# A change to a kernel

A Trainium2 kernel in Tile for eight cores. Each change is traced through the code before it is run; then its result is given, and at the end why.

## The inputs

From the reference program:

~~~python
kernel_name = 'mk_conv_seq_d2_conv_nchw256_492b0d'
~~~

The reference program's inputs, by name, type and shape, before any split over the cores:

~~~text
x: bfloat16 [16, 256, 32, 32]
L0_conv_w_qkv: bfloat16 [768, 256]
L0_conv_w_proj: bfloat16 [256, 256]
L0_conv_b_proj: bfloat16 [256]
L0_conv_g1: bfloat16 [256]
L0_conv_beta1: bfloat16 [256]
L0_conv_g2: bfloat16 [256]
L0_conv_beta2: bfloat16 [256]
L0_conv_w1: bfloat16 [1024, 256]
L0_conv_b1: bfloat16 [1024]
L0_conv_w2: bfloat16 [256, 1024]
L0_conv_b2: bfloat16 [256]
L1_conv_wf: bfloat16 [32, 256]
L1_conv_bf: bfloat16 [32]
L1_conv_wg: bfloat16 [32, 256]
L1_conv_bg: bfloat16 [32]
L1_conv_wh: bfloat16 [32, 256]
L1_conv_bh: bfloat16 [32]
L1_conv_wv: bfloat16 [256, 32]
L1_conv_bv: bfloat16 [256]
L1_conv_gamma: bfloat16 [1]
~~~

## The kernel

This version passes the check below. Lines that stand in the diff are not repeated here, as marked.

~~~python
from concourse import mybir
from concourse.masks import make_identity
from concourse.kernels.custom_comms.mesh import tile_mesh_allgather_device
F32 = mybir.dt.float32
F32R = mybir.dt.float32r
F16 = mybir.dt.float16
BF16 = mybir.dt.bfloat16
AF = mybir.ActivationFunctionType
OP = mybir.AluOpType
AX = mybir.AxisListType
SHIFT = 32.0
SCALE = 32.0 ** -0.5
def input_shard_spec():
    return {"x": (("core_a", "core_b", "hbm"), None, None, None)}
def kernel(tc, ins, outs):
    nc = tc.nc
    nc.scalar.preload_act_table_set("natural_log_exp_and_others")
    with (
        tc.sbuf_pool(name="const", bufs=1) as cp,
        tc.sbuf_pool(name="end", bufs=1) as ep,
        tc.psum_pool(name="ps", bufs=1) as pp,
    ):
# ... lines 23 to 29 stand in the diff
    for _ in g:
        pass
class Feed:
    def __init__(self, *gens):
        self.gens = list(gens)
    def step(self, n=1):
        for _ in range(n):
            while self.gens:
                try:
                    next(self.gens[0])
                    break
                except StopIteration:
                    self.gens.pop(0)
    def drain(self):
        while self.gens:
            self.step()
class Kernel:
    def __init__(self, tc, nc, ins, outs, cp, wp, pp):
        self.tc, self.nc, self.ins, self.out = tc, nc, ins, outs[0]
# ... lines 49 to 55 stand in the diff
        return self.wp.tile(shape, dt, name=tag, tag=tag, bufs=bufs)
    def ps_s(self):
# ... lines 58 to 67 stand in the diff
        drain(self.stats(0))
        self.wqkv([0, 2])
        drain(self.qk(0, 0))
# ... lines 71 to 94 stand in the diff
        na = wt("y", [128, 2048], BF16, 2)
        nc_ = wt("y", [128, 2048], BF16, 2)
        nb = wt("hr", [128, 4096], BF16, 1)
        def part(t, a, b, c):
            return t[:, a : a + b * c].rearrange("p (b c) -> p b c", b=b)
        self.wq_n = part(na, 0, 6, 256)
        self.wp_n = part(na, 1536, 2, 256)
        gb = part(nc_, 0, 4, 256)
        self.w1_n = part(nb, 0, 8, 256)
        self.w2_n = part(nb, 2048, 2, 1024)
        self.g1b, self.be1b, self.g2b, self.be2b = (gb[:, j, :] for j in range(4))
        self.x = [ct("x%d" % i, [128, 2, 1024], BF16) for i in range(2)]
        for k in range(2):
            nc.sync.dma_start(
                self.x[0][:, k, :], ins["x"][0, 128 * k : 128 * k + 128, :, :].rearrange("p a b -> p (a b)")
            )
        nc.scalar.dma_start(self.g1b, ins["L0_conv_g1"][:].partition_broadcast(128))
        for j in (0, 2, 4):
            nc.scalar.dma_start(
                self.wq_n[:, j : j + 2, :],
                ins["L0_conv_w_qkv"][128 * j : 128 * j + 256, :].rearrange("(j p) c -> p j c", p=128),
            )
        for t, n in ((self.be1b, "beta1"), (self.g2b, "g2"), (self.be2b, "beta2")):
            nc.sync.dma_start(t, ins["L0_conv_" + n][:].partition_broadcast(128))
        for k in range(2):
            nc.sync.dma_start(
                self.x[1][:, k, :], ins["x"][1, 128 * k : 128 * k + 128, :, :].rearrange("p a b -> p (a b)")
            )
        nc.sync.dma_start(self.wp_n, ins["L0_conv_w_proj"][:, :].rearrange("(j p) c -> p j c", p=128))
        nc.sync.dma_start(self.w1_n, ins["L0_conv_w1"][:, :].rearrange("(j p) c -> p j c", p=128))
        nc.sync.dma_start(self.w2_n, ins["L0_conv_w2"][:, :].rearrange("(j p) c -> p j c", p=128))
        self.wfgh_n = ct("wfgh_n", [32, 3, 256], BF16)
        for j, n in enumerate("fgh"):
            nc.sync.dma_start(self.wfgh_n[:, j, :], ins["L1_conv_w" + n][:, :])
        self.wv_n = ct("wv_n", [128, 2, 32], BF16)
        nc.sync.dma_start(self.wv_n[:], ins["L1_conv_wv"][:, :].rearrange("(j p) c -> p j c", p=128))
    def consts(self):
        nc, ct, ins = self.nc, self.ct, self.ins
        self.vinit()
        self.id32 = ct("id32", [128, 128], F32)
        make_identity(nc, self.id32[:])
        onesf = ct("onesf", [128, 128], F32)
        nc.vector.memset(onesf[:], 1.0 / 256.0)
        self.ones_b = ct("ones_b", [128, 128], BF16)
        nc.vector.tensor_copy(self.ones_b[:], onesf[:])
        self.ones_r = ct("ones_r", [128, 128], F32R)
        nc.vector.tensor_copy(self.ones_r[:], onesf[:])
        self.one1 = ct("one1", [128, 2], F32)
# ... lines 143 to 157 stand in the diff
        self.wqh = ct("wqh", [128, 2, 768], F16)
        self.wql = ct("wql", [128, 2, 768], F16)
        self.wmean = ct("wmean", [128, 6], F32)
    def wqkv(self, js):
        nc, wt = self.nc, self.wt
        for j in js:
            wg = wt("wg", [128, 256], F32, 2)
            m = self.wmean[:, j : j + 1]
            nc.vector.scalar_tensor_tensor(
                wg[:], self.wq_n[:, j, :], 1.0, self.g1b, op0=OP.mult, op1=OP.mult, accum_out=m
            )
            nc.vector.tensor_scalar(m, m, -1.0 / 256.0, None, op0=OP.mult)
            nc.vector.tensor_scalar(wg[:], wg[:], m, None, op0=OP.add)
            if j not in (2, 3):
                wb = wt("wb", [128, 256], F32, 1)
                nc.vector.scalar_tensor_tensor(
                    wb[:], self.wq_n[:, j, :], 1.0, self.be1b, op0=OP.mult, op1=OP.mult,
                    accum_out=self.bqkv[:, j : j + 1],
                )
            p = self.ps_f()
            for k in range(2):
                nc.tensor.transpose(p[:, 128 * k : 128 * k + 128], wg[:, 128 * k : 128 * k + 128], self.id32[:])
            pv = p[:, 0:256].rearrange("p (k c) -> p k c", k=2)
            cs = slice(128 * j, 128 * j + 128)
            nc.scalar.copy(self.wqh[:, :, cs], pv)
            nc.vector.tensor_tensor(self.wql[:, :, cs], pv, self.wqh[:, :, cs], op=OP.subtract)
    def prep2(self):
        nc, ct, wt = self.nc, self.ct, self.wt
        self.vf = ct("vf", [128, 32], F32)
        nc.vector.tensor_copy(self.vf[:], self.vecs[:])
        self.idb = ct("idb", [128, 128], BF16)
        nc.vector.tensor_copy(self.idb[:], self.id32[:])
        self.idr = ct("idr", [128, 128], F32R)
        nc.vector.tensor_copy(self.idr[:], self.id32[:])
        yield
        self.w1T = ct("w1T", [128, 2, 1024], F16)
        self.b1 = ct("b1", [128, 8], F32)
        m1 = ct("m1", [128, 8], F32)
        for j in range(8):
            wb = wt("wb", [128, 256], F32, 1)
            wg = wt("wg", [128, 256], F32, 2)
            nc.vector.scalar_tensor_tensor(
                wb[:], self.w1_n[:, j, :], 1.0, self.be2b, op0=OP.mult, op1=OP.mult, accum_out=self.b1[:, j : j + 1]
            )
            m = m1[:, j : j + 1]
            nc.vector.scalar_tensor_tensor(
                wg[:], self.w1_n[:, j, :], 1.0, self.g2b, op0=OP.mult, op1=OP.mult, accum_out=m
            )
            nc.vector.tensor_scalar(m, m, -1.0 / 256.0, None, op0=OP.mult)
            nc.vector.tensor_scalar(wg[:], wg[:], m, None, op0=OP.add)
            yield
            p = self.ps_f()
            for k in range(2):
                nc.tensor.transpose(p[:, 128 * k : 128 * k + 128], wg[:, 128 * k : 128 * k + 128], self.id32[:])
            nc.vector.tensor_copy(
                self.w1T[:, :, 128 * j : 128 * j + 128], p[:, 0:256].rearrange("p (k c) -> p k c", k=2)
            )
            yield
        nc.vector.tensor_tensor(self.b1[:], self.b1[:], self.vf[:, 2:10], op=OP.add)
        self.w2T = ct("w2T", [128, 8, 256], BF16)
        yield from self.trans_bf(self.w2_n, 2, 8, self.w2T)
        self.wpT = ct("wpT", [128, 2, 256], F32R)
        yield from self.trans_bf(self.wp_n, 2, 2, self.wpT)
        bv = ct("bv", [128, 2, 2], F32R)
        nc.vector.tensor_copy(bv[:], self.bqkv[:, 4:6].unsqueeze(2).to_broadcast([128, 2, 2]))
        self.bproj = ct("bproj", [128, 2], F32)
        for m in range(2):
            p = self.ps_f()
            for k in range(2):
# ... lines 227 to 233 stand in the diff
            for j in range(3):
                nc.tensor.transpose(
                    p[:, 96 * k + 32 * j : 96 * k + 32 * j + 32],
# ... lines 237 to 244 stand in the diff
        p = self.ps_f()
        for j in range(2):
            nc.tensor.transpose(p[0:32, 128 * j : 128 * j + 128], wvg[:, j, :], self.id32[:])
        self.wvT = ct("wvT", [32, 256], F32R)
        nc.vector.tensor_copy(self.wvT[:], p[0:32, 0:256])
        bh = ct("bh", [32, 2], F32R)
        nc.vector.tensor_copy(bh[:], self.vf[0:32, 16:17].to_broadcast([32, 2]))
        yield
        self.cb = ct("cb", [128, 2], F32)
        for m in range(2):
            p = self.ps_f()
            self.mm(p[:, 0:2], self.wvT[:, 128 * m : 128 * m + 128], bh[:])
            nc.vector.scalar_tensor_tensor(
                self.cb[:, m : m + 1], self.vf[:, 12 + m : 13 + m], self.vf[:, 17:18], p[:, 0:1],
                op0=OP.mult, op1=OP.add,
            )
            yield
    def trans_bf(self, src, nj, nk, dst):
        nc = self.nc
        for k0 in range(0, nk, 4):
            ks = min(4, nk - k0)
            p = self.ps_f(BF16)
            for k in range(ks):
                for j in range(nj):
                    c = 128 * (k * nj + j)
                    nc.tensor.transpose(
                        p[:, c : c + 128], src[:, j, 128 * (k0 + k) : 128 * (k0 + k) + 128], self.idb[:]
                    )
            nc.vector.tensor_copy(
                dst[:, k0 : k0 + ks, :], p[:, 0 : 128 * ks * nj].rearrange("p (k c) -> p k c", k=ks)
# ... lines 275 to 293 stand in the diff
        rs = self.rs[i] = wt("rstd", [128, 1024], F32, 2)
        for n in range(2):
            c = slice(512 * n, 512 * n + 512)
            sq = wt("sqh", [128, 2, 512], F32R, 1)
            for k in range(2):
                if i == 0:
# ... lines 300 to 306 stand in the diff
        x, rs = self.x[i], self.rs[i]
        qd, kd = [], []
        for a in range(2):
            qd.append(wt("qp", [128, 1024], F32R, 5))
            kd.append(wt("kp", [128, 1024], F32R, 5))
            self.q[i, 2 * g + a], self.k[i, 2 * g + a] = qd[a], kd[a]
        kk = wt("t4", [128, 1024], F32R, 4)
        hi = wt("t4", [128, 1024], F32R, 4)
        lo = wt("t4", [128, 1024], F32R, 4)
        t = wt("t4", [128, 1024], F32, 4)
        b = self.bqkv[:, g : g + 1]
        def spread(dst, row, src, eng):
            for a in range(2):
                for h in range(2):
                    p0 = 64 * a + 32 * h
# ... lines 322 to 343 stand in the diff
        for t in self.v:
            nc.gpsimd.memset(t[:].bitcast(F32), 0.0)
            nc.gpsimd.memset(t[:, :, 64:96].bitcast(F32), 1.0)
            nc.gpsimd.memset(t[:, :, 192:224].bitcast(F32), 1.0)
    def vscale(self, i):
        nc = self.nc
        rs = self.rs[i]
        pt = self.ps_f()
        for j in range(8):
            nc.tensor.matmul(
                pt[:, 2 * j : 2 * j + 2], rs[0:1, 128 * j : 128 * j + 128], self.one1[0:1, :], start=True, stop=True
            )
        self.rt = self.wt("rt", [128, 8, 2], F32, 1)
        nc.vector.tensor_copy(self.rt[:], pt[:, 0:16].rearrange("p (j c) -> p j c", j=8))
# ... lines 358 to 458 stand in the diff
        c = slice(512 * n, 512 * n + 512)
# ... lines 460 to 572 stand in the diff
        nc = self.nc
        ev = self.wt("ev", [128, 8, 2048], BF16, 1)
        for i in range(2):
            tile_mesh_allgather_device(
                self.tc, ev[:], self.ob[i][:].rearrange("p m n -> p (m n)"), "R p f -> S p R f",
                replica_groups=[list(range(8))],
            )
            for r in range(8):
                nc.sync.dma_start(
                    self.out[2 * r + i, :, :, :].rearrange("(m p) a b -> p m (a b)", p=128),
                    ev[:, r, :].rearrange("p (m n) -> p m n", m=2),
                )
~~~

## The check

Each version is built for the chip and then run in the instruction-level simulator with its race detector on. The run must end, and the outputs must be finite and agree with the reference within bounds. A version can fail by a data race, a semaphore race, a deadlock, NaN or inf, wrong values, a read of memory that it has not written, or a refusal by the build. The simulator fills memory that was never written with NaN and refuses most reads of bytes that still belong to an earlier tile. Tile gives a tile its slot at its first write; tiles of one tag take their slots in the order in which the code first writes them, while other ready work may be reordered; a deadlock over slots is found when the kernel is built. The race detector takes semaphore waits and drains, with what follows from them, as order. Queue order serves between TensorE's matmuls and transposes, except in the row-tile case below; on another engine it does not order a compute instruction's write after an earlier compute instruction's read, whatever the distance. It also counts as data races, when nothing orders them, two engines on one PSUM bank and 32-partition quadrant, reads included; two matmuls from different row tiles of one tiling mode into one bank and quadrant; and two Pool instructions in which different Q7 cores both read or both write the same 16 partitions, the cores being counted from each operand's start partition. A wait on an engine's compute instruction covers its earlier compute instructions. Most reads of SBUF or PSUM bytes last written under another tensor's name are refused, padding included.

## Change 1, to the kernel above

~~~diff
--- before.py
+++ after.py
@@ -23,7 +23,8 @@
         k = Kernel(tc, nc, ins, outs, cp, None, pp)
         k.ob = [ep.tile([128, 2, 1024], BF16, name="ob%d" % i) for i in range(2)]
         with tc.sbuf_pool(name="work", bufs=1) as k.wp:
-            k.build()
+            with tc.manual_schedule(engines={mybir.EngineType.PE}):
+                k.build()
         with tc.sbuf_pool(name="gat", bufs=1) as k.wp:
             k.gather()
 def drain(g):
@@ -49,7 +50,9 @@
         self.cp, self.wp, self.pp = cp, wp, pp
         self.q, self.k, self.rs = {}, {}, {}
         self.o, self.y, self.y2 = {}, {}, {}
-        self.fast_tail = False
+        self.fa, self.ga, self.hs = {}, {}, {}
+        self.units, self.wide, self.last = [], False, {}
+        self.count = self.drained = 0
     def ct(self, name, shape, dt):
         return self.cp.tile(shape, dt, name=name)
     def wt(self, tag, shape, dt, bufs):
@@ -58,10 +61,30 @@
         return self.pp.tile([128, 1024], F32, name="s", tag="s", bufs=2)
     def ps_a(self):
         return self.pp.tile([128, 1024], F32, name="acc", tag="acc", bufs=1)
+    def pair(self):
+        if self.wide:
+            t = self.ps_s()
+            return t[:, 0:512], t[:, 512:1024]
+        return self.ps_f()[:], self.ps_f()[:]
     def ps_f(self, dt=F32):
         return self.pp.tile([128, 512 if dt == F32 else 1024], dt, name="f", tag="f", bufs=2)
     def mm(self, out, l, r, start=True, stop=True):
         self.nc.tensor.matmul(out, l, r, start=start, stop=stop)
+    def mmr(self, out, l, r, p, start, stop):
+        key = (out.tensor.name, out.offset // 512)
+        if self.last.get(key, (p, 0))[0] != p and self.last[key][1] >= self.drained:
+            self.nc.tensor.drain()
+            self.drained = self.count
+        self.nc.tensor.matmul(out, l[p : p + 64], r[p : p + 64], start=start, stop=stop)
+        self.last[key] = (p, self.count)
+        self.count += 1
+    def mm2(self, o0, o1, t0, t1, start=True, stop=True):
+        n = len(t0)
+        for ph, (a, b, ta, tb) in enumerate(((o0, o1, t0, t1), (o1, o0, t1, t0))):
+            for j in range(n):
+                first, last = ph == 0 and j == 0 and start, ph == 1 and j == n - 1 and stop
+                for out, (l, r), p in ((a, ta[j], 0), (b, tb[j], 64)):
+                    self.mmr(out, l, r, p, first, last)
     def build(self):
         self.load()
         self.consts()
@@ -71,24 +94,40 @@
         self.wqkv([4, 5])
         self.vscale(0)
         drain(self.vproj(0, 0))
-        feed = Feed(self.rest0(), self.stats(1), self.qk(1, 0), self.prep2(), self.qk(1, 1), self.rest1())
-        feed2 = Feed(self.vproj(1, 3), self.ffn(0, 0), self.ffn(0, 1), self.l1(0))
-        feed3 = Feed(self.ffn(1, 0))
-        units = [(0, pr, qh) for pr in range(4) for qh in range(2)] + [(1, pr, qh) for qh in range(2) for pr in range(4)]
-        self.attention(units, feed, feed2, feed3)
-        feed3.drain()
-        self.fast_tail = True
-        drain(self.ffn(1, 1))
-        drain(self.l1(1))
+        f0 = Feed(self.rest0(), self.stats(1), self.qk(1, 0), self.prep2(), self.qk(1, 1), self.rest1())
+        f1 = Feed(self.vproj(1, 3), self.ffn(0, 0), self.ffn(0, 1), self.l1a(0))
+        f2 = Feed(self.l1c(0), self.ffn(1, 0))
+        with self.tc.manual_schedule(engines={mybir.EngineType.Activation}):
+            for pr in range(4):
+                self.group([(0, pr, 0), (0, pr, 1)])
+            self.group([(1, 0, 0), (1, 1, 0)])
+            self.group([(1, 2, 0), (1, 3, 0)])
+            self.group([(1, 0, 1), (1, 1, 1)])
+            self.group([(1, 2, 1), (1, 3, 1)])
+            n = len(self.units)
+            self.l1units(0, n - 16)
+            self.run({0: (f0, 1), 60: (f0, 99), 70: (f1, 2), n - 18: (f1, 99), n - 6: (f2, 2)})
+            f2.drain()
+            self.wide = True
+            drain(self.ffn(1, 1))
+            drain(self.l1a(1))
+            self.units = []
+            self.l1units(1, 0)
+            self.run({})
+            drain(self.l1c(1))
     def rest0(self):
         for pr in range(1, 4):
             yield from self.vproj(0, pr)
         self.wqkv([1, 3])
         yield
         yield from self.qk(0, 1)
+    def gate(self, n):
+        while self.n < n:
+            yield
     def rest1(self):
         self.vscale(1)
         for pr in range(3):
+            yield from self.gate(16 * pr + 22)
             yield from self.vproj(1, pr)
     def load(self):
         nc, ins, ct, wt = self.nc, self.ins, self.ct, self.wt
@@ -143,15 +182,17 @@
         nc.vector.memset(self.one1[:], 1.0)
         self.vecs = ct("vecs", [128, 32], BF16)
         v = self.vecs
-        nc.vector.memset(v[:], 0.0)
-        def col(c, n, k, p=128):
-            nc.gpsimd.dma_start(v[0:p, c : c + k], ins[n][:].rearrange("(j p) -> p j", p=p))
+        nc.gpsimd.memset(v[:], 0.0)
+        def col(c, n, k, p=128, p0=0):
+            nc.gpsimd.dma_start(v[p0 : p0 + p, c : c + k], ins[n][:].rearrange("(j p) -> p j", p=p))
         col(0, "L0_conv_b_proj", 2)
         col(2, "L0_conv_b1", 8)
         col(10, "L0_conv_b2", 2)
         col(12, "L1_conv_bv", 2)
-        col(14, "L1_conv_bf", 1, 32)
-        col(15, "L1_conv_bg", 1, 32)
+        for p0 in (0, 64):
+            nc.gpsimd.memset(v[p0 + 32 : p0 + 64, 15:16], 1.0)
+            col(14, "L1_conv_bf", 1, 32, p0)
+            col(15, "L1_conv_bg", 1, 32, p0)
         col(16, "L1_conv_bh", 1, 32)
         nc.gpsimd.dma_start(v[:, 17:18], ins["L1_conv_gamma"][:].partition_broadcast(128))
         self.bqkv = ct("bqkv", [128, 6], F32)
@@ -227,7 +268,8 @@
                 self.mm(p[:, 0:2], self.wpT[:, k, 128 * m : 128 * m + 128], bv[:, k, :], k == 0, k == 1)
             nc.vector.tensor_tensor(self.bproj[:, m : m + 1], p[:, 0:1], self.vf[:, m : m + 1], op=OP.add)
             yield
-        self.wfg = ct("wfg", [128, 2, 96], F32R)
+        self.wfg = ct("wfg", [128, 2, 2, 128], F32R)
+        nc.gpsimd.memset(self.wfg[:].bitcast(F32), 0.0)
         self.wh = ct("wh", [128, 2, 32], BF16)
         p = self.ps_f(BF16)
         for k in range(2):
@@ -237,8 +279,10 @@
                     self.wfgh_n[:, j, 128 * k : 128 * k + 128],
                     self.idb[0:32, 0:32],
                 )
-        nc.vector.tensor_copy(self.wfg[:], p[:, 0:192].rearrange("p (k c) -> p k c", k=2))
-        nc.vector.tensor_copy(self.wh[:], self.wfg[:, :, 64:96].bitcast(F32))
+        pv = p[:, 0:192].rearrange("p (k j c) -> p k j c", k=2, j=3)
+        for c in (0, 64):
+            nc.vector.tensor_copy(self.wfg[:, :, :, c : c + 32], pv[:, :, 0:2, :])
+        nc.vector.tensor_copy(self.wh[:], pv[:, :, 2, :])
         yield
         wvg = ct("wvg", [128, 2, 32], F32)
         nc.vector.tensor_scalar(wvg[:], self.wv_n[:], self.vf[:, 17:18], None, op0=OP.mult)
@@ -275,19 +319,19 @@
             )
             yield
     def rstd(self, xr, sq, r):
-        nc, wt = self.nc, self.wt
-        t = wt("lnt", [128, 512], F32, 2)
-        pm = self.ps_f()
-        for k in range(2):
-            self.mm(pm[:], self.ones_b[:], xr[:, k, :], k == 0, k == 1)
-        nc.scalar.activation(t[:], pm[:], AF.Square)
-        pv = self.ps_f()
-        for k in range(2):
-            self.mm(pv[:], self.ones_r[:], sq[:, k, :], k == 0, k == 1)
-        nc.vector.tensor_tensor(t[:], pv[:], t[:], op=OP.subtract)
+        nc = self.nc
+        t = self.wt("lnt", [128, 512], F32, 1)
+        pm, pv = self.pair()
+        self.mm2(
+            pm, pv, [(self.ones_b[:], xr[:, k, :]) for k in range(2)], [(self.ones_r[:], sq[:, k, :]) for k in range(2)]
+        )
+        yield
+        nc.scalar.activation(t[:], pm, AF.Square)
+        nc.vector.tensor_tensor(t[:], pv, t[:], op=OP.subtract)
         nc.vector.tensor_scalar(t[:], t[:], 0.0, 1e-5, op0=OP.max, op1=OP.add)
+        yield
         nc.scalar.activation(t[:], t[:], AF.Ln)
-        nc.scalar.activation(r[:], t[:], AF.Exp, scale=-0.5)
+        nc.scalar.activation(r, t[:], AF.Exp, scale=-0.5)
     def stats(self, i):
         nc, wt = self.nc, self.wt
         x = self.x[i]
@@ -300,7 +344,7 @@
                     nc.scalar.activation(sq[:, k, :], x[:, k, c], AF.Square)
                 else:
                     nc.gpsimd.tensor_tensor(sq[:, k, :], x[:, k, c], x[:, k, c], op=OP.mult)
-            self.rstd(x[:, :, c], sq, rs[:, c])
+            yield from self.rstd(x[:, :, c], sq, rs[:, c])
             yield
     def qk(self, i, g):
         nc, wt = self.nc, self.wt
@@ -322,22 +366,24 @@
                     eng.dma_start(
                         dst[a][64 * h + row : 64 * h + row + 32, :].bitcast(F32), src[p0 : p0 + 32, :].bitcast(F32)
                     )
+        p = self.proj_x(x, 256 + 128 * g)
+        yield
         for n in range(2):
             c = slice(512 * n, 512 * n + 512)
-            p = self.proj_x(x, 256 + 128 * g, n)
-            nc.vector.tensor_tensor(kk[:, c], p[:], rs[:, c], op=OP.mult)
-            yield
+            nc.vector.tensor_tensor(kk[:, c], p[n], rs[:, c], op=OP.mult)
         spread(kd, 0, kk, nc.sync)
         spread(kd, 32, kk, nc.gpsimd)
+        yield
+        p = self.proj_x(x, 128 * g)
+        yield
         for n in range(2):
             c = slice(512 * n, 512 * n + 512)
-            p = self.proj_x(x, 128 * g, n)
-            nc.vector.tensor_tensor(t[:, c], p[:], rs[:, c], op=OP.mult)
+            nc.vector.tensor_tensor(t[:, c], p[n], rs[:, c], op=OP.mult)
             nc.vector.tensor_scalar(hi[:, c], t[:, c], b, None, op0=OP.add)
             nc.vector.scalar_tensor_tensor(lo[:, c], t[:, c], b, hi[:, c].bitcast(F32), op0=OP.add, op1=OP.subtract)
-            yield
         spread(qd, 0, hi, nc.sync)
         spread(qd, 32, lo, nc.gpsimd)
+        yield
     def vinit(self):
         nc = self.nc
         self.v = [self.ct("v%d" % p, [128, 8, 224], F32R) for p in range(4)]
@@ -358,101 +404,147 @@
     def vproj(self, i, pr):
         nc = self.nc
         x = self.x[i]
-        p = self.ps_f()
-        for j in range(8):
-            n = 0
-            for w in (self.wqh, self.wql):
+        p = self.pair()
+        for j in range(4):
+            t = [
+                [
+                    (x[:, k, 512 * n + 128 * j : 512 * n + 128 * j + 128], w[:, k, 512 + 64 * pr : 576 + 64 * pr])
+                    for w in (self.wqh, self.wql) for k in range(2)
+                ]
+                for n in range(2)
+            ]
+            self.mm2(p[0][:, 64 * j : 64 * j + 64], p[1][:, 64 * j : 64 * j + 64], t[0], t[1])
+        yield
+        for n in range(2):
+            pv = p[n][:, 0:256].rearrange("p (j h c) -> p j h c", j=4, h=2)
+            for h in range(2):
+                nc.vector.tensor_tensor(
+                    self.v[pr][:, 4 * n : 4 * n + 4, 128 * h : 128 * h + 32], pv[:, :, h, :],
+                    self.rt[:, 4 * n : 4 * n + 4, 0:1].to_broadcast([128, 4, 32]), op=OP.mult,
+                )
+        yield
+    def proj_x(self, x, c0):
+        p = self.pair()
+        t = [
+            [(w[:, k, c0 : c0 + 128], x[:, k, 512 * n : 512 * n + 512]) for w in (self.wqh, self.wql) for k in range(2)]
+            for n in range(2)
+        ]
+        self.mm2(p[0], p[1], t[0], t[1])
+        return p
+    def group(self, subs):
+        g = {"subs": subs}
+        for kt in range(8):
+            for b in range(2):
+                self.units.append((g, kt, b))
+    def l1units(self, i, at):
+        g = {"l1": i}
+        self.units[at:at] = [(g, kt, None) for kt in range(8)]
+    def scores(self, u):
+        g, kt, b = u
+        t = self.ps_s()
+        ks = slice(128 * kt, 128 * kt + 128)
+        for h in range(2):
+            if b is None:
+                fa, ga = self.fa[g["l1"]], self.ga[g["l1"]]
+                l, r = ga[64 * h : 64 * h + 34, ks], fa[64 * h : 64 * h + 34, 512 * h : 512 * h + 512]
+            else:
+                i, pr, qh = g["subs"][b]
+                l = self.k[i, pr][64 * h : 64 * h + 64, ks]
+                r = self.q[i, pr][64 * h : 64 * h + 64, 512 * qh : 512 * qh + 512]
+            self.mm(t[:, 512 * h : 512 * h + 512], l, r)
+        return t
+    def av(self, g, kt, ps):
+        if kt == 0:
+            if "l1" in g:
+                self.l1acc = g["acc"] = [self.ps_f(), self.ps_f()]
+            else:
+                g["acc"] = self.ps_a()
+        if "l1" in g:
+            a = [t[0:64, :] for t in g["acc"]]
+            hs = self.hs[g["l1"]]
+            t = [(hs[:, kt, :], ps[0][:, 512 * n : 512 * n + 512]) for n in range(2)]
+            self.mm2(a[0], a[1], [t[0]], [t[1]], kt == 0, kt == 7)
+            return
+        a = [g["acc"][:, 512 * n : 512 * n + 512] for n in range(2)]
+        t = []
+        for b in range(2):
+            v = self.v[g["subs"][b][1]]
+            t.append([(v[:, kt, 96 * h : 96 * h + 128], ps[b][:, 512 * h : 512 * h + 512]) for h in range(2)])
+        for ph in range(2):
+            for h in range(2):
+                for b, p in ((ph, 0), (1 - ph, 64)):
+                    l, r = t[b][h]
+                    self.mmr(
+                        a[b], l, r, p,
+                        kt == 0 and ph == 0 and h == 0, kt == 7 and ph == 1 and h == 1,
+                    )
+            if ph == 0:
+                yield
+        if kt == 7:
+            self.later += [self.finish(g)]
+    def av_pieces(self, u, ps):
+        r = self.av(u[0], u[1], ps)
+        return r
+    def run(self, feeds):
+        nc, units = self.nc, self.units
+        self.later = []
+        s = {0: self.scores(units[0])}
+        p, work, feed = {}, [], (None, 0)
+        for n, u in enumerate(units):
+            self.n = n
+            feed = feeds.get(n, feed)
+            if feed[1] == 99:
+                self.n = 999
+                feed[0].drain()
+                feed = (None, 0)
+            if n + 1 < len(units):
+                s[n + 1] = self.scores(units[n + 1])
+            self.pieces(work, 1)
+            l1 = u[2] is None
+            p[n] = self.wt("p", [128, 1024], F32R, 5)
+            if l1:
+                nc.scalar.activation(p[n][:], s.pop(n)[:], AF.Exp)
+                work.append((n, self.av(u[0], u[1], [p.pop(n)]), 1))
+            else:
+                nc.scalar.activation(p[n][:], s.pop(n)[:], AF.Exp, bias=-SHIFT, scale=SCALE)
+                if u[2] == 1:
+                    work.append((n, self.av(u[0], u[1], [p.pop(n - 1), p.pop(n)]), 2))
+            for g in list(self.later):
+                if next(g, 1):
+                    self.later.remove(g)
+            if feed[0] is not None:
+                feed[0].step(feed[1])
+        while work:
+            self.pieces(work, 1)
+        for g in self.later:
+            drain(g)
+    def pieces(self, work, k):
+        if not work:
+            return
+        n, gen, left = work[0]
+        if next(gen, 1):
+            work.pop(0)
+    def finish(self, g):
+        nc, wt = self.nc, self.wt
+        acc = g["acc"]
+        for i, pr, qh in g["subs"]:
+            if (i, 0) not in self.o:
                 for k in range(2):
-                    self.mm(
-                        p[:, 64 * j : 64 * j + 64], x[:, k, 128 * j : 128 * j + 128],
-                        w[:, k, 512 + 64 * pr : 576 + 64 * pr], n == 0, n == 3,
-                    )
-                    n += 1
-            if j == 3:
-                yield
-        pv = p[:].rearrange("p (j h c) -> p j h c", j=8, h=2)
-        for h in range(2):
-            nc.vector.tensor_tensor(
-                self.v[pr][:, :, 128 * h : 128 * h + 32], pv[:, :, h, :],
-                self.rt[:, :, 0:1].to_broadcast([128, 8, 32]), op=OP.mult,
-            )
-        yield
-    def proj_x(self, x, c0, n):
-        p = self.ps_f()
-        c = 0
-        for w in (self.wqh, self.wql):
-            for k in range(2):
-                self.mm(p[:], w[:, k, c0 : c0 + 128], x[:, k, 512 * n : 512 * n + 512], c == 0, c == 3)
-                c += 1
-        return p
-    def attention(self, groups, feed, feed2, feed3):
-        nc, wt = self.nc, self.wt
-        units = [(g, kt) for g in groups for kt in range(8)]
-        s, p, acc = {}, {}, {}
-        def scores(n):
-            (i, pr, qh), kt = units[n]
-            t = s[n] = self.ps_s()
-            for h in range(2):
-                b = 64 * h
-                self.mm(
-                    t[:, 512 * h : 512 * h + 512],
-                    self.k[i, pr][b : b + 64, 128 * kt : 128 * kt + 128],
-                    self.q[i, pr][b : b + 64, 512 * qh : 512 * qh + 512],
-                )
-        def av(n):
-            g, kt = units[n]
-            i, pr, qh = g
-            if kt == 0:
-                acc[g] = self.ps_a()
-            a = acc[g]
-            for h in range(2):
-                for r in range(2):
-                    self.mm(
-                        a[:, 512 * r : 512 * r + 512],
-                        self.v[pr][64 * r : 64 * r + 64, kt, 96 * h : 96 * h + 128],
-                        p[n][64 * r : 64 * r + 64, 512 * h : 512 * h + 512],
-                        kt == 0 and h == 0, kt == 7 and h == 1,
-                    )
-            if kt == 7:
-                self.finish(g, a)
-        scores(0)
-        for n in range(len(units)):
-            if n + 1 < len(units):
-                i1 = units[n + 1][0][0]
-                if i1 == 1 and units[n][0][0] == 0:
-                    feed.drain()
-                scores(n + 1)
-            if n:
-                av(n - 1)
-            p[n] = wt("p", [128, 1024], F32R, 3)
-            nc.scalar.activation(p[n][:], s[n][:], AF.Exp, bias=-SHIFT, scale=SCALE)
-            i = units[n][0][0]
-            if i == 0:
-                feed.step()
-            else:
-                if n > 66:
-                    feed2.step()
-                if n == 96:
-                    feed2.drain()
-                if n > 98:
-                    feed3.step()
-        av(len(units) - 1)
-    def finish(self, g, acc):
-        nc, wt = self.nc, self.wt
-        i, pr, qh = g
-        if (i, 0) not in self.o:
-            for k in range(2):
-                self.o[i, k] = wt("ot", [128, 1024], F32R, 2)
-        t = wt("at", [128, 512], F32, 2)
-        nc.vector.tensor_copy(t[:], acc[:, 0:512])
-        nc.vector.tensor_tensor(t[:], acc[:, 512:1024], t[:], op=OP.add)
-        rl = wt("rl", [128, 512], F32, 2)
+                    self.o[i, k] = wt("ot", [128, 1024], F32R, 2)
+        t = wt("at", [128, 1024], F32, 1)
+        for b in range(2):
+            nc.vector.tensor_copy(t[:, 512 * b : 512 * b + 512], acc[:, 512 * b : 512 * b + 512])
+        nc.vector.tensor_scalar(t[64:128, :], t[64:128, :], 2.0**-62, 2.0**62, op0=OP.max, op1=OP.min)
+        yield
+        yield
+        rl = wt("rl", [128, 1024], F32, 1)
         nc.scalar.activation(rl[64:128, :], t[64:128, :], AF.Ln)
         nc.scalar.activation(rl[0:64, :], rl[64:128, :], AF.Exp, scale=-1.0)
-        b = 64 * (pr % 2)
-        nc.vector.tensor_tensor(
-            self.o[i, pr // 2][b : b + 64, 512 * qh : 512 * qh + 512], t[0:64, :], rl[0:64, :], op=OP.mult
-        )
+        for b, (i, pr, qh) in enumerate(g["subs"]):
+            cs, r0 = slice(512 * b, 512 * b + 512), 64 * (pr % 2)
+            nc.vector.tensor_tensor(
+                self.o[i, pr // 2][r0 : r0 + 64, 512 * qh : 512 * qh + 512], t[0:64, cs], rl[0:64, cs], op=OP.mult
+            )
     def ffn(self, i, n):
         nc, wt = self.nc, self.wt
         x = self.x[i]
@@ -460,113 +552,122 @@
         if n == 0:
             self.y2[i] = wt("y2", [128, 2, 1024], F32R, 1)
         y = wt("y", [128, 2, 512], F32, 2)
-        yr = wt("yr", [128, 2, 512], BF16, 1)
+        yr = wt("yb", [128, 2, 512], BF16, 1)
         sq = wt("sqh", [128, 2, 512], F32R, 1)
+        p = self.pair()
+        t = [[(self.wpT[:, k, 128 * m : 128 * m + 128], self.o[i, k][:, c]) for k in range(2)] for m in range(2)]
+        self.mm2(p[0], p[1], t[0], t[1])
+        yield
         for m in range(2):
-            p = self.ps_f()
-            for k in range(2):
-                self.mm(p[:], self.wpT[:, k, 128 * m : 128 * m + 128], self.o[i, k][:, c], k == 0, k == 1)
             nc.vector.scalar_tensor_tensor(
-                y[:, m, :], p[:], self.bproj[:, m : m + 1], x[:, m, c], op0=OP.add, op1=OP.add
-            )
-            nc.gpsimd.tensor_copy(yr[:, m, :], y[:, m, :])
+                y[:, m, :], p[m], self.bproj[:, m : m + 1], x[:, m, c], op0=OP.add, op1=OP.add
+            )
+            (nc.vector if self.wide else nc.gpsimd).tensor_copy(yr[:, m, :], y[:, m, :])
+        yield
+        for m in range(2):
             nc.scalar.activation(sq[:, m, :], y[:, m, :], AF.Square)
-            yield
+        yield
         rs = wt("rstdh", [128, 512], F32, 1)
-        self.rstd(yr, sq, rs)
-        yh = wt("yh", [128, 2, 512], F16, 1)
+        yield from self.rstd(yr, sq, rs[:])
+        yh = wt("yb", [128, 2, 512], F16, 1)
         for m in range(2):
             nc.vector.tensor_tensor(yh[:, m, :], y[:, m, :], rs[:], op=OP.mult)
         yield
         hr = wt("hr", [128, 8, 512], F16, 1)
-        for f in range(8):
-            p = self.ps_f()
-            for k in range(2):
-                self.mm(p[:], self.w1T[:, k, 128 * f : 128 * f + 128], yh[:, k, :], k == 0, k == 1)
-            if f % 2:
-                nc.scalar.activation(hr[:, f, :], p[:], AF.Relu, bias=self.b1[:, f : f + 1])
-            else:
-                nc.vector.tensor_scalar(hr[:, f, :], p[:], self.b1[:, f : f + 1], 0.0, op0=OP.add, op1=OP.max)
-            yield
+        for f in range(0, 8, 2):
+            p = self.pair()
+            t = [[(self.w1T[:, k, 128 * (f + e) : 128 * (f + e) + 128], yh[:, k, :]) for k in range(2)] for e in range(2)]
+            self.mm2(p[0], p[1], t[0], t[1])
+            yield
+            nc.scalar.activation(hr[:, f, :], p[0], AF.Relu, bias=self.b1[:, f : f + 1])
+            nc.vector.tensor_scalar(hr[:, f + 1, :], p[1], self.b1[:, f + 1 : f + 2], 0.0, op0=OP.add, op1=OP.max)
+        yield
         y2 = self.y2[i]
+        p = self.pair()
+        for f in range(0, 8, 2):
+            t = [[(self.w2T[:, f + e, 128 * m : 128 * m + 128], hr[:, f + e, :]) for e in range(2)] for m in range(2)]
+            self.mm2(p[0], p[1], t[0], t[1], f == 0, f == 6)
+            yield
         for m in range(2):
-            p = self.ps_f()
-            for f in range(8):
-                self.mm(p[:], self.w2T[:, f, 128 * m : 128 * m + 128], hr[:, f, :], f == 0, f == 7)
-                if f in (1, 3, 5):
-                    yield
             nc.vector.scalar_tensor_tensor(
-                y2[:, m, c], p[:], self.vf[:, 10 + m : 11 + m], y[:, m, :], op0=OP.add, op1=OP.add
-            )
-            yield
-    def ps_l(self):
-        if self.fast_tail:
-            return self.pp.tile([128, 512], F32, name="s", tag="s", bufs=2)
-        return self.ps_f()
-    def l1(self, i):
+                y2[:, m, c], p[m], self.vf[:, 10 + m : 11 + m], y[:, m, :], op0=OP.add, op1=OP.add
+            )
+        yield
+    def l1a(self, i):
         nc, wt = self.nc, self.wt
         y2 = self.y2[i]
         y2b = wt("hr", [128, 2, 1024], BF16, 1)
-        nc.gpsimd.tensor_copy(y2b[:], y2[:].bitcast(F32))
-        fa = wt("t4", [34, 1024], F32R, 4)
-        ga = wt("t4", [34, 1024], F32R, 4)
-        nc.gpsimd.memset(ga[32:34, :].bitcast(F32), 1.0)
-        for n in range(2):
-            c = slice(512 * n, 512 * n + 512)
-            for j, d in ((0, fa), (1, ga)):
-                p = self.ps_l()
-                for k in range(2):
-                    self.mm(p[0:32, :], self.wfg[:, k, 32 * j : 32 * j + 32], y2[:, k, c], k == 0, k == 1)
-                nc.vector.tensor_scalar(d[0:32, c], p[0:32, :], self.vf[0:32, 14 + j : 15 + j], None, op0=OP.add)
-            yield
+        for m in range(2):
+            (nc.vector if self.wide else nc.gpsimd).tensor_copy(y2b[:, m, :], y2[:, m, :].bitcast(F32))
+        fa = self.fa[i] = wt("t4", [128, 1024], F32R, 4)
+        ga = self.ga[i] = wt("t4", [128, 1024], F32R, 4)
+        for j, d in ((0, fa), (1, ga)):
+            p = self.pair()
+            t = [[(self.wfg[:, k, j, :], y2[:, k, 512 * n : 512 * n + 512]) for k in range(2)] for n in range(2)]
+            self.mm2(p[0], p[1], t[0], t[1])
+            yield
+            for n in range(2):
+                nc.vector.tensor_scalar(
+                    d[:, 512 * n : 512 * n + 512], p[n], self.vf[:, 14 + j : 15 + j], None, op0=OP.add
+                )
+        hs = self.hs[i] = wt("hs", [128, 8, 64], F32R, 1)
+        nc.gpsimd.memset(hs[:, :, 32:64].bitcast(F32), 1.0)
+        yield
         mx = wt("mx", [128, 8, 2], F32, 1)
         for j in range(8):
-            for n in range(2):
-                p = self.ps_l()
-                self.mm(p[:], fa[0:32, 128 * j : 128 * j + 128], ga[0:32, 512 * n : 512 * n + 512])
-                nc.vector.reduce_max(mx[:, j, n : n + 1], p[:], axis=AX.X)
-            yield
-        hs = wt("hs", [128, 8, 64], F32R, 1)
-        nc.gpsimd.memset(hs[:, :, 32:64].bitcast(F32), 1.0)
-        p = self.ps_f()
-        for j in range(8):
-            for k in range(2):
-                self.mm(p[:, 32 * j : 32 * j + 32], y2b[:, k, 128 * j : 128 * j + 128], self.wh[:, k, :], k == 0, k == 1)
-        nc.vector.tensor_copy(hs[:, :, 0:32], p[:, 0:256].rearrange("p (j c) -> p j c", j=8))
-        yield
+            p = self.pair()
+            for h in range(2):
+                r = slice(64 * h, 64 * h + 32)
+                self.mm(p[h], fa[r, 128 * j : 128 * j + 128], ga[r, 512 * h : 512 * h + 512])
+            yield
+            for h in range(2):
+                nc.vector.reduce_max(mx[:, j, h : h + 1], p[h], axis=AX.X)
+        p = self.pair()
+        for j in range(4):
+            t = [[(y2b[:, k, 512 * n + 128 * j : 512 * n + 128 * j + 128], self.wh[:, k, :]) for k in range(2)] for n in range(2)]
+            self.mm2(p[0][:, 32 * j : 32 * j + 32], p[1][:, 32 * j : 32 * j + 32], t[0], t[1])
+        yield
+        for n in range(2):
+            nc.vector.tensor_copy(hs[:, 4 * n : 4 * n + 4, 0:32], p[n][:, 0:128].rearrange("p (j c) -> p j c", j=4))
         mhl = wt("mhl", [128, 8, 2], F32R, 1)
         nc.vector.tensor_tensor(mx[:, :, 0], mx[:, :, 0], mx[:, :, 1], op=OP.max)
         nc.vector.tensor_scalar(mhl[:, :, 0], mx[:, :, 0], -1.0, None, op0=OP.mult)
         nc.vector.scalar_tensor_tensor(
             mhl[:, :, 1], mx[:, :, 0], -1.0, mhl[:, :, 0].bitcast(F32), op0=OP.mult, op1=OP.subtract
         )
-        for n in range(2):
-            p = self.ps_l()
-            for j in range(4):
-                self.mm(p[0:2, 128 * j : 128 * j + 128], mhl[:, 4 * n + j, :], self.idr[:])
-            nc.vector.tensor_copy(fa[32:34, 512 * n : 512 * n + 512], p[0:2, :])
-        yield
+        yield
+        p = self.pair()
+        for j in range(4):
+            c = slice(128 * j, 128 * j + 128)
+            self.mm2(p[0][0:2, c], p[1][0:2, c], [(mhl[:, j, :], self.idr[:])], [(mhl[:, 4 + j, :], self.idr[:])])
+        yield
+        for n in range(2):
+            c = slice(512 * n, 512 * n + 512)
+            nc.vector.tensor_copy(fa[32:34, c], p[n][0:2, :])
+            nc.vector.tensor_copy(fa[96:98, c], p[n][0:2, :])
+        yield
+    def l1c(self, i):
+        nc, wt = self.nc, self.wt
+        y2 = self.y2[i]
+        acc = self.l1acc
         rl = wt("t4", [64, 1024], F32, 4)
         xn = wt("t4", [32, 1024], F32R, 4)
         for n in range(2):
             c = slice(512 * n, 512 * n + 512)
-            acc = self.ps_f()
-            for kt in range(8):
-                s = self.ps_l()
-                self.mm(s[:], ga[:, 128 * kt : 128 * kt + 128], fa[:, c])
-                pt = wt("p1", [128, 512], F32R, 2)
-                nc.scalar.activation(pt[:], s[:], AF.Exp)
+            nc.scalar.activation(rl[32:64, c], acc[n][32:64, :], AF.Ln)
+            nc.scalar.activation(rl[0:32, c], rl[32:64, c], AF.Exp, scale=-1.0)
+            nc.vector.tensor_tensor(xn[:, c], acc[n][0:32, :], rl[0:32, c], op=OP.mult)
+            if not self.wide:
                 yield
-                self.mm(acc[0:64, :], hs[:, kt, :], pt[:], kt == 0, kt == 7)
-            nc.scalar.activation(rl[32:64, c], acc[32:64, :], AF.Ln)
-            nc.scalar.activation(rl[0:32, c], rl[32:64, c], AF.Exp, scale=-1.0)
-            nc.vector.tensor_tensor(xn[:, c], acc[0:32, :], rl[0:32, c], op=OP.mult)
-            yield
+        for n in range(2):
+            c = slice(512 * n, 512 * n + 512)
+            p = self.pair()
             for m in range(2):
-                p = self.ps_l()
-                self.mm(p[:], self.wvT[:, 128 * m : 128 * m + 128], xn[:, c])
+                self.mm(p[m], self.wvT[:, 128 * m : 128 * m + 128], xn[:, c])
+            yield
+            for m in range(2):
                 nc.vector.scalar_tensor_tensor(
-                    self.ob[i][:, m, c], p[:], self.cb[:, m : m + 1], y2[:, m, c].bitcast(F32), op0=OP.add, op1=OP.add
+                    self.ob[i][:, m, c], p[m], self.cb[:, m : m + 1], y2[:, m, c].bitcast(F32), op0=OP.add, op1=OP.add
                 )
             yield
     def gather(self):
~~~

### Trace

1. Hunks in order.
 - `build` goes under a PE manual schedule; an Activation one is nested inside it.
 - State dicts, `pair`, `mmr`, `mm2`: K=128 products split into 64-row tiles, with drains.
 - `build`, `rest1`: unit list, feeds at fixed unit numbers, `gate`.
 - `vecs`: zeroing moves to Pool; columns 14/15 also fill partitions 64..95, and ones go at 32..63 and 96..127.
 - `wfg` becomes [128,2,2,128]; `wh` comes directly from PSUM.
 - `rstd`, `stats`, `qk`, `vproj`, `proj_x` use pairs and yields.
 - `attention` becomes `scores`/`av`/`run`/`finish`; tag `p` has 5 bufs, `at`/`rl` one.
 - `ffn` uses tag `yb`; `l1` splits into `l1a`, units and `l1c`.

2. Does `mm2` compute the whole sum? Phase 0 sends `t0` rows 0..63 to o0 and `t1` rows 64..127 to o1. Phase 1 sends `t1` rows 0..63 to o1 and `t0` rows 64..127 to o0. `first` holds at phase 0, j=0 for both outputs, which lie in different banks (two `f` tiles, or the halves of an `s` tile). Each bank gets one clear and both halves.

3. Are row tiles on one bank ordered? At the phase change, o1 has last p=64 and the new p=0; with `last[key][1] >= self.drained`, a drain is issued and `drained = count`. o0's last index is then below `drained`, so one drain serves both. For `vproj`, j=1 returns to p=0 on the same key (offset 64, `// 512` = 0), so it drains again. Its `start` clears bits of the bank only after j=0 is complete, and the Trainium skill's PSUM page says data stays. If tile names repeat, the key only causes extra drains. A new tile in a slot follows the DVE or ACT readers of the old one, whose waits cover the earlier matmuls.

4. `scores` and the `l1a` max products use plain `mm` with h=0 and h=1. Their outputs are columns 0..511 and 512..1023, or `p[0]` and `p[1]`: separate banks, so untracked row tiles do not meet.

5. Attention accumulation: bank b takes p=0 and p=64 contributions for both h; start is at kt=0, ph=0, h=0, the first write for both banks. `96*h : 96*h+128` puts head outputs in rows 0..63 and sums in 64..127. The old cross-half addition in `finish` is rightly gone.

6. Is `acc` (one buffer) reallocated too early? Unit 15 appends a two-piece generator; pieces run at n=16 and 17, and `finish` copies at n=17. Unit 17's generator allocates the next `acc` at n=18. The order holds. `finish` writes `o` two iterations later, at 19.

7. Does `l1c(0)` read its accumulator before the end? There are 128 units, and l1 units are inserted at 112..119. Unit 111's pieces run at 112 and 113; l1 kt0 at 114; kt7 at 121. `f2` begins at n-6 = 122, after kt7. `f1` is drained at 110, and the feed is then None, so nobody else asks for `f` while both slots hold `l1acc`. `l1c` reads both accumulators before its first `pair()`. No slot cycle there.

8. Tag `ot` (2): the first `o[1,*]` write is emitted at n=83 (units 64..79, pieces 80 and 81, two yields). `f1` starts at 70 with two steps each; `vproj` has 2 yields and `ffn(0,0)` 16, so `ffn(0,1)` issues its `o[0]` reads in step 19, at n=79. That is earlier. `o[0]` itself is finished at 67, before `ffn(0,0)` at 71.

9. Shared `v[pr]`: the last image-0 read is at 16pr+17 and the gate is 16pr+22. For pr=3 the last read is at 65 and the rewrite begins at 70. The drain at 60 sets `self.n = 999`, when groups 0..2 are past 49. Image 1 first uses v[3] after unit 81.

10. Tags `qp`/`kp` (5): `qk(1,0)` comes near steps 17..21, after group 0's scores; `qk(1,1)` near 48..51, after unit 47's scores, emitted at 46. Tag `p` (5): live tiles are at most a pair plus two or three. `t4`: `fa`, `ga`, `rl`, `xn` are four.

11. `yb` (1): `yr` is read by the `rstd` matmuls, emitted before `yh`'s first write. `y2[1]` waits for `l1c(0)`, which precedes `ffn(1,0)` in `f2`.

12. New operands in `l1`: zero columns of `wfg` make rows 32..63 and 96..127 of `ga` equal to the bias ones, and of `fa` equal to zero; rows 32:34 and 96:98 of `fa` then get the negative maximum. Each 34-row contraction reads written rows. `hs` block `4n+j` matches key block kt, and `mhl` halves match `4+j`.

13. Could the Pool memsets on `v` race? The full memset reaches partitions 32..47 with core 2; the later one, starting at 32, uses core 0. Both write column 15. The Trainium skill's GPSIMD page says consecutive Pool instructions are no barrier. Here Tile tracks the overlap and owes a semaphore; the `col` DMAs on that queue also wait for the full memset. Closed by that dependency.

14. Space, bytes per partition. Work: y 8192, hr 8192, qp and kp 40960, t4 16384, p 20480, rstd 8192, sqh 4096, lnt 2048, wg and wb 3072, ot and y2 16384, at and rl 8192, yb and rstdh 4096, hs 2048, small 192: 142528. Const: about 61280, of which v is 28672. `ob` 8192. Total 212000 against about 208 KiB; padding of tiny tiles adds about 130. It fits by under 1 KiB. PSUM: s 4 + acc 2 + f 2 = 8 banks.

15. Pairs read by two engines (`rstd`, the Relu pair) split by bank, so no collision. The nested `manual_schedule` is not explained by printed lines; it is taken as keeping PE in emission order.

16. No fault was found. The riskiest access is the row-tile switch inside one accumulating bank, closed by `self.nc.tensor.drain()` under the PE manual schedule. The narrow SBUF margin and the Pool memset come next. The forecast is a pass.

Verdict before the run: it passes the check (chance of passing: 72 in 100).

### Result

The version passed the check.

## Why change 1 passed

A near version read memory that it had not written, or went out of bounds:

~~~text
concourse.bass_interp.WorkerFailure: Worker process crashed during simulation: 1 (exit code 1), 2 (exit code 1), 3 (exit code 1), 4 (exit code 1), 5 (exit code 1), 6 (exit code 1), 7 (exit code 1), 8 (exit code 1)
Worker 1 raised RuntimeError: Attempt to read data for sbuf tensor ot_956 (id: 85) accessed memory that's uninitialized
(The other workers' errors are in this exception's `raised`, and on stderr.)
~~~

From that version to this one:

~~~diff
--- before.py
+++ after.py
@@ -107,5 +107,5 @@
             n = len(self.units)
             self.l1units(0, n - 16)
-            self.run({0: (f0, 1), 60: (f0, 99), 64: (f1, 2), n - 18: (f1, 99), n - 6: (f2, 2)})
+            self.run({0: (f0, 1), 60: (f0, 99), 70: (f1, 2), n - 18: (f1, 99), n - 6: (f2, 2)})
             f2.drain()
             self.wide = True
@@ -122,7 +122,11 @@
         yield
         yield from self.qk(0, 1)
+    def gate(self, n):
+        while self.n < n:
+            yield
     def rest1(self):
         self.vscale(1)
         for pr in range(3):
+            yield from self.gate(16 * pr + 22)
             yield from self.vproj(1, pr)
     def load(self):
@@ -488,6 +492,8 @@
         p, work, feed = {}, [], (None, 0)
         for n, u in enumerate(units):
+            self.n = n
             feed = feeds.get(n, feed)
             if feed[1] == 99:
+                self.n = 999
                 feed[0].drain()
                 feed = (None, 0)
~~~

The easiest place to break is the hand-over from image 0's attention to `ffn(0, 0)`, placed only by the unit number in `run`.

The last image-0 group is units 48..63. Its final `av` generator is queued at n=63 and its pieces run at 64 and 65. `finish` takes its first step at 65, and after two bare yields writes `self.o` at 67.

With `70: (f1, 2)`, both steps of `vproj(1, 3)` run at 70, and the third step, the first piece of `ffn(0, 0)`, reads `self.o[0, k]` at 71. That is four units after the last write.

The near version had `64: (f1, 2)`. The same third step then came at n=65, before the writes of 67. Rows 64..127 of `o[0, 1]`, the part of pr=3, had not been written. The message names `ot_956` as uninitialized; tag `ot` holds only these tiles. It names no instruction, but the only printed lines that read `self.o` are the operands of the `wpT` product in `ffn`. The gates in the same diff hold nothing here: `rest1` reaches its three at n=51, 53 and 55, past 22, 38 and 54, so the start number alone separates the two versions.

Starting at 64 also put `vproj(1, 3)`'s write of `v[3]` before the piece at 65 that still reads image 0's values. 70 clears it too.

The deciding rule comes from the check and the message: most reads of unwritten bytes are refused, and this one was. From the code, a read emitted before its write has no such write to wait for.

On a chip. No chip run of this version is shown, and a pass in the simulator leaves that open.

The trace in hindsight. The forecast was right. Step 8 decided it: "`o[0]` itself is finished at 67, before `ffn(0,0)` at 71". Both numbers recount, and they are the margin the near version lacked. Step 9's 65 and 70 for `v[3]` also hold.

One number is loose, step 10's "near steps 17..21". `rest0` has 11 yields and `stats(1)` 6, so `qk(1,0)` takes steps 18..21; the slot argument still stands.

The space sum of step 14 recounts to 142528 + 61280 + 8192 = 212000 bytes, and the build's acceptance settles that doubt. Step 15 guessed how the nested `manual_schedule` behaves; the result shows it accepted here and no more.

To carry over. When a hand-placed feed starts a consumer at a fixed unit number, count the producer's delayed pieces and bare yields to its last write, and check that the consumer's first read is emitted after it.
